# A change to a kernel

A Trainium2 kernel in Tile. Each change is traced through the code before it is run; then its result is given, and at the end why.

## The inputs

From the reference program:

~~~python
kernel_name = 'mk_cond_seq_d1_seqx_r2_b22e02'
~~~

The reference program's inputs, by name, type and shape:

~~~text
x: float32 [2, 2048, 576]
cond_1152: float32 [2, 576]
L0_cond_W_qkv: float32 [576, 1728]
L0_cond_b_qkv: float32 [1728]
L0_cond_W_proj: float32 [576, 576]
L0_cond_b_proj: float32 [576]
L0_cond_W_fc1: float32 [576, 2304]
L0_cond_b_fc1: float32 [2304]
L0_cond_W_fc2: float32 [2304, 576]
L0_cond_b_fc2: float32 [576]
L0_cond_W_ada: float32 [576, 3456]
L0_cond_b_ada: float32 [3456]
~~~

## The kernel

This version passes the check below. Parts that the changes do not touch are left out, as marked.

~~~python
import math
from contextlib import ExitStack
import concourse.bass as bass
import concourse.tile as tile
from concourse import mybir
from concourse.bass import ds, ts
from concourse.masks import make_identity
from concourse._compat import with_exitstack
F32 = mybir.dt.float32
AF = mybir.ActivationFunctionType
ALU = mybir.AluOpType
AX = mybir.AxisListType
PSUM = bass.MemoryType.PSUM
DRAM = bass.MemoryType.DRAM
P = 128
EPS = 1e-06
@with_exitstack
def dit_block_kernel(
    ctx: ExitStack,
    tc: tile.TileContext,
    x: bass.AP,
    cond: bass.AP,
# ... lines 23 to 33 left out
):
    nc = tc.nc
    B, L, C = x.shape
    H = 16
    D = C // H
    FF = w_fc1.shape[1]
    SCALE = D ** (-0.5)
    KC = (C + P - 1) // P
    KL = C - (KC - 1) * P
    CP = KC * P
    QB = 512
    NQB = L // QB
    TB = QB // P
    HA = D + 1
    NF = FF // P
    C2 = C // 2
    HALF = L // 2
    NG = HALF // (2 * P)
    def seq(ins):
        return tc.keep_in_program_order(ins)
    def rows(kc):
        return P if kc < KC - 1 else KL + 1
    def pieces(w):
        return w[0 : (KC - 1) * P].rearrange("(kc p) n -> p kc n", p=P), w[(KC - 1) * P : C]
    const = ctx.enter_context(tc.tile_pool(name="const", bufs=1))
    scratch = ctx.enter_context(tc.tile_pool(name="scratch", bufs=1, space=DRAM))
    qk_d = [scratch.tile([2 * C, L], F32, name=f"qk_d{b}") for b in range(B)]
    v_d = [scratch.tile([L, H * HA], F32, name=f"v_d{b}") for b in range(B)]
    wpr_d = [scratch.tile([C + 1, C], F32, name=f"wpr_d{b}") for b in range(B)]
    w2_d = [scratch.tile([FF, C], F32, name=f"w2_d{b}") for b in range(B)]
    gb_d = [scratch.tile([C], F32, name=f"gb_d{b}") for b in range(B)]
    NB = B * NQB
    o_d = [scratch.tile([C, QB], F32, name=f"o_d{k}") for k in range(NB)]
    sum_d = [scratch.tile([H, QB], F32, name=f"sum_d{k}") for k in range(NB)]
    rec_d = [scratch.tile([H, QB], F32, name=f"rec_d{k}") for k in range(NB)]
    m_d = [scratch.tile([P, TB], F32, name=f"m_d{u}") for u in range(NB * H)]
    ident = const.tile([P, P], F32, name="ident")
    make_identity(nc, ident)
    qscale = const.tile([P, 1], F32, name="qscale")
    nc.vector.memset(qscale, 1.0)
    nc.vector.memset(qscale[0:64, :], SCALE)
    mod = const.tile([P, 4, KC, B], F32, name="mod")
    nc.vector.memset(mod, 0.0)
    nc.vector.memset(mod[KL : KL + 1, :, KC - 1, :], 1.0)
    def stats_of(pool, src, mv, name):
        st = pool.tile([P, 2, nc.vector.BN_STATS_DIM], F32, tag="st", name=f"st_{name}", bufs=4)
        for n in range(2):
            seq(nc.vector.bn_stats(out=st[:, n, :], in_=src[:, ts(n, C2)]))
        seq(nc.vector.bn_aggr(out=mv, in_=st))
    def rstd_of(pool, mvs, name):
        n = mvs.shape[1]
        rs = pool.tile([P, TB], F32, tag="rs", name=f"rs_{name}", bufs=2)
        y = rs[:, :n]
        v = pool.tile([P, TB], F32, tag="va", name=f"va_{name}", bufs=2)[:, :n]
        t = pool.tile([P, TB], F32, tag="te", name=f"te_{name}", bufs=2)[:, :n]
        whole = lambda a: a.bitcast(mybir.dt.int32)
        seq(nc.vector.tensor_scalar_add(v, mvs[:, :, 1], EPS))
        seq(nc.vector.tensor_single_scalar(whole(t), whole(v), 1, op=ALU.arith_shift_right))
# ... lines 92 to 96 left out
        for _ in range(3):
# ... lines 98 to 100 left out
        nm = pool.tile([P, TB], F32, tag="nm", name=f"nm_{name}", bufs=2)
# ... lines 102 to 106 left out
        return rs, nm
    def modulated(dst, pt, norm, kc, b, on_act):
        sc, sh = (mod[:, 2 * norm + i, kc, b : b + 1] for i in range(2))
        if on_act:
            seq(nc.scalar.activation(dst, pt, AF.Identity, bias=sh, scale=sc))
        else:
            seq(nc.vector.tensor_scalar(dst, pt, sc, sh, op0=ALU.mult, op1=ALU.add))
    with ExitStack() as front:
        enter = front.enter_context
        ps_w = enter(tc.tile_pool(name="ps_w", bufs=3, space=PSUM))
        ps_b = enter(tc.tile_pool(name="ps_b", bufs=2, space=PSUM))
        def wide(name):
            return ps_w.tile([P, 2, 512], F32, tag="w", name=name)
        def bank(name):
            return ps_b.tile([P, 512], F32, tag="b", name=name)
        evp = enter(tc.tile_pool(name="ev", bufs=4))
        wq_p = enter(tc.tile_pool(name="wqkv", bufs=1))
        hp = enter(tc.tile_pool(name="h", bufs=2))
        lnp = enter(tc.tile_pool(name="ln", bufs=4))
        ap = enter(tc.tile_pool(name="ada", bufs=1))
        awp = enter(tc.tile_pool(name="ada_w", bufs=2))
        wgp = enter(tc.tile_pool(name="wg", bufs=3))
        c_in = ap.tile([B, CP], F32, name="c_in")
        nc.vector.memset(c_in, 0.0)
        nc.vector.memset(c_in[:, C : C + 1], 1.0)
        c_raw = ap.tile([B, C], F32, name="c_raw")
        seq(nc.sync.dma_start(out=c_raw, in_=cond))
        def load_ada(part):
            cols = ts(part, C)
            wa = awp.tile([P, KC, C], F32, tag="wa", name=f"wa_{part}")
            main, last = pieces(w_ada)
            seq(nc.sync.dma_start(out=wa[:, 0 : KC - 1, :], in_=main[:, :, cols]))
            seq(nc.sync.dma_start(out=wa[0:KL, KC - 1, :], in_=last[:, cols]))
            seq(nc.sync.dma_start(out=wa[KL : KL + 1, KC - 1, :], in_=b_ada[cols].unsqueeze(0)))
            return wa
        def queries_keys_values(b, tb):
            mvs = lnp.tile([P, TB, nc.vector.BN_AGGR_DIM], F32, tag="mv", name=f"mv_{b}_{tb}", bufs=2)
            xts, xns = [], []
            for i in range(TB):
                xt = lnp.tile([P, C], F32, tag="xt", name=f"xt_{b}_{tb}_{i}", bufs=8)
# ... lines 147 to 152 left out
            for i in range(TB):
                xn = lnp.tile([P, CP], F32, tag="xn", name=f"xn_{b}_{tb}_{i}", bufs=6)
# ... lines 155 to 163 left out
            hT = hp.tile([P, KC, QB], F32, tag="hT", name=f"hT_{b}_{tb}")
# ... lines 165 to 170 left out
            for m in range(2 * C // P):
# ... lines 172 to 182 left out
                ev = evp.tile([P, QB], F32, tag="ev", name=f"ev_{b}_{tb}_{m}")
# ... lines 184 to 191 left out
            for i in range(TB):
# ... lines 193 to 205 left out
                vt = evp.tile([P, H, HA], F32, tag="vt", name=f"vt_{b}_{t}", bufs=3)
# ... lines 207 to 219 left out
        w_in = wq_p.tile([P, KC, 3 * C], F32, name="w_in")
        main, last = pieces(w_qkv)
# ... lines 222 to 230 left out
        pt = bank("pt_c")
        for kc in range(KC):
            seq(nc.tensor.transpose(pt[:, ts(kc, B)], c_in[:, ts(kc, P)], ident[:B, :B]))
        cT = ap.tile([P, KC, B], F32, name="cT")
        seq(nc.vector.tensor_copy(cT.rearrange("p k b -> p (k b)"), pt[:, 0 : KC * B]))
        c_bc = ap.tile([P, B, KC, P], F32, name="c_bc")
# ... lines 237 to 268 left out
        def gates(part, made):
            wa = was.pop(part)
            for b in range(B):
# ... lines 272 to 283 left out
                g = ap.tile([P, C], F32, name=f"gate_{part}_{b}")
# ... lines 285 to 291 left out
        def gated(jobs):
            ws = []
            def load(i):
                src, rows_, n = jobs[i][:3]
                w = wgp.tile([P, 3, C], F32, tag="wg_in", name=f"wgi_{i}")
                seq(nc.gpsimd.dma_start(out=w[:rows_, :n, :], in_=src))
                ws.append(w)
# ... lines 299 to 302 left out
            for i, (_, rows_, n, gs, dsts) in enumerate(jobs):
                if i + 2 < len(jobs):
                    load(i + 2)
                for b in range(B):
                    wg = wgp.tile([P, 3, C], F32, tag="wg", name=f"wg_{i}_{b}")
# ... lines 308 to 316 left out
        def later():
# ... lines 318 to 329 left out
            half = [ap.tile([P, C], F32, name=f"half_{b}") for b in range(B)]
            for b in range(B):
                seq(nc.vector.tensor_scalar_mul(half[b], g2[b], 0.5))
                r = ap.tile([1, C], F32, name=f"b2_{b}")
# ... lines 334 to 375 left out
        for _ in rest:
            pass
    NU = NB * H
    with ExitStack() as main_part:
        pool = lambda name, bufs, **kw: main_part.enter_context(
            tc.tile_pool(name=name, bufs=bufs, **kw)
        )
        ps_s = pool("ps_s", 2, space=PSUM)
        ps_f = pool("ps_f", 2, space=PSUM)
# ... lines 385 to 387 left out
        np_ = pool("n", 2)
        bp = pool("blk", 2)
        mp = pool("mlp", 2)
        xp = pool("xn", 4)
        class Unit:
            def __init__(self, u):
                self.u = u
                self.blk, self.h = divmod(u, H)
                self.b, self.qb = divmod(self.blk, NQB)
                self.es = {}
            def load_keys(self):
                u, b, h = self.u, self.b, self.h
                self.kT = kp.tile([P, HALF], F32, tag="kT", name=f"kT_{u}")
                self.qT = kp.tile([P, QB], F32, tag="qT", name=f"qT_{u}")
                for i in range(2):
                    at = ds(64 * i, D)
                    seq(
                        nc.sync.dma_start(
                            out=self.kT[at, :], in_=qk_d[b][ds(C + h * D, D), ts(i, HALF)]
                        )
                    )
                    seq(
                        nc.sync.dma_start(
                            out=self.qT[at, :], in_=qk_d[b][ds(h * D, D), ts(self.qb, QB)]
                        )
                    )
            def load_values(self):
                self.v = kp.tile([P, L // P * HA + 64 - HA], F32, tag="v", name=f"v_{self.u}")
                nt = L // P * HA
                seq(nc.vector.memset(self.v[:, nt:], 0.0))
                seq(
                    nc.sync.dma_start(
                        out=self.v[:, :nt].rearrange("p (t e) -> p t e", e=HA),
                        in_=v_d[self.b].rearrange("(t p) e -> p t e", p=P)[
                            :, :, ds(self.h * HA, HA)
                        ],
                    )
                )
            def scores(self, g):
                e = ep.tile([P, 2, 2, QB], F32, tag="e", name=f"e_{self.u}_{g}")
                self.es[g] = e
                tiles = []
                for j in range(2):
                    s = ps_s.tile([P, 2, 512], F32, tag="s", name=f"s_{self.u}_{g}_{j}")
                    for i in range(2):
                        at = ds(64 * i, D)
                        for c in range(2):
                            seq(
                                nc.tensor.matmul(
                                    s[ts(c, 64), i, :],
                                    lhsT=self.kT[at, ds((2 * g + j) * P + 64 * c, 64)],
                                    rhs=self.qT[at, :],
                                    start=True,
                                    stop=True,
                                )
                            )
                    tiles.append(s)
                return tiles
            def keep(self, g, tiles):
                for j, s in enumerate(tiles):
                    seq(nc.scalar.copy(self.es[g][:, j], s))
            def maxima(self, g):
                e = self.es[g].rearrange("p j i n -> p (j i n)")
                top = lambda out, x, y: seq(nc.vector.tensor_max(out, x, y))
                if g == 0:
                    return
                if g == 1:
                    self.acc = np_.tile([P, 4 * QB], F32, tag="acc", name=f"acc_{self.u}", bufs=1)
                    top(self.acc, self.es[0].rearrange("p j i n -> p (j i n)"), e)
                    return
                a = self.acc
                if g < NG - 1:
                    top(a, a, e)
                    return
                h = 2 * QB
                top(a[:, :h], a[:, :h], a[:, h:])
                top(a[:, :QB], a[:, :QB], a[:, QB:h])
                top(a[:, h:], e[:, :h], e[:, h:])
                top(a[:, h : h + QB], a[:, h : h + QB], a[:, h + QB :])
                self.am = a[:, :QB]
                top(self.am, a[:, :QB], a[:, h : h + QB])
            def turn(self):
                self.pt = bank(f"mt_{self.u}").rearrange("p (i n) -> p i n", i=TB)
                for i in range(TB):
                    seq(
                        nc.tensor.transpose(
                            self.pt[:, i, :],
                            self.am.rearrange("p (n i) -> p i n", i=TB)[:, i, :],
                            ident,
                        )
                    )
            def across(self):
                mx = np_.tile([P, TB], F32, tag="mx", name=f"mx_{self.u}")
                seq(nc.vector.tensor_reduce(out=mx, in_=self.pt, op=ALU.max, axis=AX.X))
                seq(nc.sync.dma_start(out=m_d[self.u], in_=mx))
                self.m = np_.tile([P, QB], F32, tag="m", name=f"m_{self.u}")
                flat = m_d[self.u].rearrange("p i -> (p i)")
                seq(nc.sync.dma_start(out=self.m, in_=flat.partition_broadcast(P)))
            def less(self, g):
                e = self.es[g].rearrange("p j i n -> p (j i) n")
                m = self.m.unsqueeze(1).to_broadcast([P, 4, QB])
                seq(nc.vector.tensor_sub(e, e, m))
            def exps(self, g):
                e = self.es[g].rearrange("p j i n -> p (j i n)")
                seq(nc.scalar.activation(e, e, AF.Exp))
            def weigh(self, g):
                if g == 0:
                    self.av = ps_v.tile([P, 2, 512], F32, tag="av", name=f"av_{self.u}")
                e = self.es.pop(g)
                for j in range(2):
                    for r in range(2):
                        for i in range(2):
                            c = 2 * g + j
                            seq(
                                nc.tensor.matmul(
                                    self.av[ts(i, 64), r, :],
                                    lhsT=self.v[ts(r, 64), ds((c + i * (HALF // P)) * HA, 64)],
                                    rhs=e[ts(r, 64), j, i, :],
                                    start=(c == 0),
                                    stop=(c == HALF // P - 1),
                                )
                            )
            def take(self):
                self.up = np_.tile([P, QB], F32, tag="up", name=f"up_{self.u}", bufs=1)
                seq(nc.scalar.copy(self.up, self.av[:, 0, :]))
                seq(nc.vector.tensor_add(self.up, self.up, self.av[:, 1, :]))
            def store(self):
                o = np_.tile([P, QB], F32, tag="o", name=f"o_{self.u}", bufs=1)
                seq(nc.scalar.copy(o[:HA, :], self.up[64 : 64 + HA, :]))
                seq(nc.vector.tensor_add(o[:HA, :], o[:HA, :], self.up[:HA, :]))
                seq(nc.sync.dma_start(out=o_d[self.blk][ts(self.h, D), :], in_=o[1:HA, :]))
                seq(nc.sync.dma_start(out=sum_d[self.blk][ds(self.h, 1), :], in_=o[0:1, :]))
        NT3 = 3
        state = {"wpr": None, "turn": 0}
        flat_rows = lambda t: t.rearrange("h (a x) -> (h a) x", x=H * QB // P)
        def bank(name):
            return ps_f.tile([P, 512], F32, tag="f", name=name)
        def room(name):
            if not state["busy"]:
                state["turn"] += 1
                if state["turn"] % 3:
                    t = ps_s.tile([P, 2, 512], F32, tag="s", name=name)
                    return [t[:, n, :] for n in range(2)]
            return [bank(f"{name}_{n}") for n in range(2)]
        def load_cols(key, w, bias, lo, n):
            t = mp.tile([P, KC, 2 * P], F32, tag="w1", name=f"w1_{key}_{lo}")
            main, last = pieces(w)
            cols = ds(lo, n)
            seq(nc.gpsimd.dma_start(out=t[:, 0 : KC - 1, :n], in_=main[:, :, cols]))
            seq(nc.gpsimd.dma_start(out=t[0:KL, KC - 1, :n], in_=last[:, cols]))
            seq(
                nc.gpsimd.dma_start(out=t[KL : KL + 1, KC - 1, :n], in_=bias[cols].unsqueeze(0))
            )
            return t
        def load_square(key, src):
            if state["wpr"] is None or state["wpr"][0] != key:
                t = bp.tile([P, KC, C], F32, tag="wpr", name=f"wpr_{key}", bufs=1)
                rest, bias = src
                main = rest[0 : (KC - 1) * P].rearrange("(kc p) n -> p kc n", p=P)
                seq(nc.gpsimd.dma_start(out=t[:, 0 : KC - 1, :], in_=main))
                seq(nc.gpsimd.dma_start(out=t[0:KL, KC - 1, :], in_=rest[(KC - 1) * P : C]))
                seq(nc.gpsimd.dma_start(out=t[KL : KL + 1, KC - 1, :], in_=bias))
                state["wpr"] = (key, t)
            return state["wpr"][1]
        def load_x(key, b, qb):
            xs = []
            for i in range(TB):
                t = bp.tile([P, C], F32, tag="x2", name=f"x2_{key}_{i}", bufs=6)
                seq(nc.gpsimd.dma_start(out=t, in_=x[b, ts(qb * TB + i, P), :]))
                xs.append(t)
            return xs
        def normed(key, xs, mvs):
            xns, by = [], []
            def make(lo, hi):
                if not by:
                    by.extend(rstd_of(bp, mvs, key))
                rs, nm = by
                for i in range(lo, hi):
                    xn = xp.tile([P, CP], F32, tag="xn", name=f"xn_{key}_{i}")
                    seq(nc.vector.memset(xn[:, C:CP], 0.0))
                    seq(
                        nc.scalar.activation(
                            xn[:, 0:C], xs[i], AF.Identity,
                            bias=nm[:, i : i + 1], scale=rs[:, i : i + 1],
                        )
                    )
                    xns.append(xn)
            half = TB // 2
            return xns, [lambda: make(0, half), lambda: make(half, TB)]
        def turned(key, xns, norm, b):
            h2 = bp.tile([P, KC, QB], F32, tag="big", name=f"h_{key}")
            state["h"] = h2
            for kc in range(0, KC, 2):
                n = min(2, KC - kc)
                pt = room(f"pt_{key}_{kc}")
                for j in range(n):
                    for i in range(TB):
                        seq(
                            nc.tensor.transpose(
                                pt[j][:, ts(i, P)], xns[i][:, ts(kc + j, P)], ident
                            )
                        )
                def take(kc=kc, n=n, pt=pt):
                    for j in range(n):
                        modulated(h2[:, kc + j, :], pt[j], norm, kc + j, b, True)
                yield 0.5 * n, take
        made = {}
        def tokens(b, tb):
            key = f"q{b}_{tb}"
            xs = load_x(key, b, tb)
            mvs = bp.tile([P, TB, nc.vector.BN_AGGR_DIM], F32, tag="mv", name=f"mv_{key}")
            yield
            yield
            for i in range(0, TB, 2):
                stats_of(bp, xs[i], mvs[:, i, :], f"{key}_{i}")
                stats_of(bp, xs[i + 1], mvs[:, i + 1, :], f"{key}_{i + 1}")
                yield
            made[key], steps = normed(key, xs, mvs)
            for f in steps:
                f()
                yield
        def projections(b, tb):
            key = f"q{b}_{tb}"
            wv = load_square("v", (w_qkv[:, 2 * C :], b_qkv[2 * C :].unsqueeze(0)))
            pairs = [(m, min(2, 2 * C // P - m)) for m in range(0, 2 * C // P, 2)]
            ws = {m: load_cols(key, w_qkv, b_qkv, m * P, n * P) for m, n in pairs[:2]}
            yield from turned(key, made.pop(key), 0, b)
            hT = state["h"]
            for at, (m, n) in enumerate(pairs):
                w = ws.pop(m)
                ev = mp.tile([P, 2, QB], F32, tag="gT", name=f"ev_{key}_{m}", bufs=5)
                for j in range(n):
                    if j == 0:
                        pq = room(f"pq_{key}_{m}") if not state["busy"] else [bank(f"pq_{key}_{m}")]
                    elif len(pq) == j:
                        pq.append(bank(f"pq_{key}_{m}_{j}"))
                    for kc in range(KC):
                        seq(
                            nc.tensor.matmul(
                                pq[j],
                                lhsT=w[: rows(kc), kc, ts(j, P)],
                                rhs=hT[: rows(kc), kc, :],
                                start=(kc == 0),
                                stop=(kc == KC - 1),
                            )
                        )
                    def take(m=m, n=n, j=j, src=pq[j], ev=ev):
                        by = SCALE if m + j < C // P else qscale if m + j == C // P else 1.0
                        seq(nc.scalar.activation(ev[:, j, :], src, AF.Copy, scale=by))
                        if j == n - 1:
                            to = qk_d[b][ds(m * P, n * P), ts(tb, QB)]
                            seq(
                                nc.gpsimd.dma_start(
                                    out=to.rearrange("(j p) q -> p j q", p=P), in_=ev[:, :n, :]
                                )
                            )
                    if j == n - 1 and at + 2 < len(pairs):
                        m2, n2 = pairs[at + 2]
                        ws[m2] = load_cols(key, w_qkv, b_qkv, m2 * P, n2 * P)
                    yield 4.27, take
            for i in range(TB):
                pv = room(f"pv_{key}_{i}")
                for n in range(2):
                    for kc in range(KC):
# ... lines 652 to 660 left out
                def take(i=i, pv=pv):
                    t = mp.tile([P, 2 * QB], F32, tag="gT", name=f"vt_{key}_{i}", bufs=5)
                    vt = t[:, : H * HA].rearrange("p (n h e) -> p n h e", n=2, h=H // 2)
                    seq(nc.vector.memset(vt[:, :, :, 0:1], 1.0))
                    for n in range(2):
                        src = pv[n][:, :C2].rearrange("p (h d) -> p h d", d=D)
                        seq(nc.scalar.copy(vt[:, n, :, 1:HA], src))
                    seq(
                        nc.gpsimd.dma_start(
                            out=v_d[b][ts(tb * TB + i, P), :], in_=t[:, : H * HA]
                        )
                    )
                if i == TB - 1 and tb == NQB - 1:
                    squares(0)
                yield 4.95, take
        outs = {}
        later = []
        def flush():
            for f in later:
                f()
            later.clear()
        def squares(k):
            b = k // NQB
            return load_square(f"p{b}", (wpr_d[b][0:C], wpr_d[b][C : C + 1]))
        def gather(k):
            sums = bp.tile([P, H * QB // P], F32, tag="sums", name=f"sums_{k}")
            seq(nc.gpsimd.dma_start(out=sums, in_=flat_rows(sum_d[k])))
            oT = bp.tile([P, KC, QB], F32, tag="big", name=f"oT_{k}")
# ... lines 689 to 703 left out
            for kc in range(KC + 2):
                if kc < KC:
                    m = P if kc < KC - 1 else KL
                    r = bp.tile([P, C], F32, tag="r", name=f"r_{k}_{kc}", bufs=3)[:, :QB]
                    f = kc * P
                    while f < kc * P + m:
                        n = min(D - f % D, kc * P + m - f)
                        seq(
# ... lines 712 to 722 left out
        begun = {}
        def load_w1(k, f):
            return load_cols(f"b{k}", w_fc1, b_fc1, f * P, 2 * P)
        def begin(k):
            b, qb = divmod(k, NQB)
            oT = outs.pop(k)
            wpr = squares(k)
            x2s = load_x(f"b{k}", b, qb)
            w1s = {f: load_w1(k, f) for f in (0, 2)}
            gb = bp.tile([P, C], F32, tag="r", name=f"gb_{k}", bufs=3)
            seq(nc.gpsimd.dma_start(out=gb, in_=gb_d[b].partition_broadcast(P)))
            mvs = bp.tile([P, TB, nc.vector.BN_AGGR_DIM], F32, tag="mv", name=f"mv2_{k}")
            xns, steps = normed(f"b{k}", x2s, mvs)
            begun[k] = (x2s, w1s, xns, steps, gb)
            for i in range(TB):
                po = room(f"po_{k}_{i}")
                for n in range(2):
                    for kc in range(KC):
                        seq(
                            nc.tensor.matmul(
                                po[n][:, :C2],
                                lhsT=oT[: rows(kc), kc, ts(i, P)],
                                rhs=wpr[: rows(kc), kc, ts(n, C2)],
                                start=(kc == 0),
                                stop=(kc == KC - 1),
                            )
                        )
                def residual(i=i, po=po):
                    for n in range(2):
                        to = x2s[i][:, ts(n, C2)]
                        seq(nc.vector.tensor_add(to, po[n][:, :C2], to))
                    stats_of(bp, x2s[i], mvs[:, i, :], f"2_{k}_{i}")
                yield 4.95, residual
            if k + 1 < NB and (k + 1) // NQB != b:
                squares(k + 1)
        def block(k):
            b, qb = divmod(k, NQB)
            if k not in begun:
                yield from begin(k)
                for f in begun[k][3]:
                    yield 0.0, f
            x2s, w1s, xns, _, gb = begun.pop(k)
            extra = [
                lambda i=i: seq(nc.vector.tensor_add(x2s[i], x2s[i], gb)) for i in range(TB)
            ]
            w2m = w2_d[b].rearrange("(f p) n -> p f n", p=P)
            w2s = {}
            def load_w2(f):
                t = mp.tile([P, 2, C], F32, tag="w2", name=f"w2_{k}_{f}", bufs=NF // NT3 // 2)
                seq(nc.gpsimd.dma_start(out=t, in_=w2m[:, f : f + 2, :]))
                w2s[f] = t
            for f in range(0, NF // NT3, 2):
                load_w2(f)
            yield from turned(f"b{k}", xns, 1, b)
            h2 = state["h"]
            per = NF // NT3
            gTs = {}
            def up_to(f):
                w1 = w1s.pop(f)
                gT = mp.tile([P, 2, QB], F32, tag="gT", name=f"gT_{k}_{f}", bufs=5)
                gTs[f] = gT
                pf = [] if state["busy"] else room(f"pf_{k}_{f}")
                for j in range(2):
                    if len(pf) == j:
                        pf.append(bank(f"pf_{k}_{f}_{j}"))
                    for kc in range(KC):
                        seq(
                            nc.tensor.matmul(
                                pf[j],
                                lhsT=w1[: rows(kc), kc, ts(j, P)],
                                rhs=h2[: rows(kc), kc, :],
                                start=(kc == 0),
                                stop=(kc == KC - 1),
                            )
                        )
                    def first(j=j, src=pf[j]):
                        seq(nc.scalar.copy(gT[:, j, :], src))
                        if j == 0:
                            if extra:
                                extra.pop(0)()
                            return
                        t = mp.tile([P, 2, QB], F32, tag="th", name=f"th_{k}_{f}", bufs=1)
                        seq(nc.scalar.activation(t, gT, AF.Square, scale=0.044715**0.5))
                        seq(
                            nc.vector.scalar_tensor_tensor(
                                t, t, 1.0, gT, op0=ALU.add, op1=ALU.mult
                            )
                        )
                        def second():
                            seq(nc.scalar.activation(t, t, AF.Tanh, scale=(2.0 / math.pi) ** 0.5))
                            seq(
                                nc.vector.scalar_tensor_tensor(
                                    gT, t, 1.0, gT, op0=ALU.add, op1=ALU.mult
                                )
                            )
                        later.append(second)
                    if j == 1 and f + 4 < NF:
                        w1s[f + 4] = load_w1(k, f + 4)
                    yield 4.27, first
            def down(part):
                f0 = part * per
                for i in range(TB):
                    py = room(f"py_{k}_{part}_{i}")
                    for n in range(2):
                        for j in range(per):
                            f = f0 + j
                            seq(
                                nc.tensor.matmul(
                                    py[n][:, :C2],
                                    lhsT=gTs[f - f % 2][:, f % 2, ts(i, P)],
                                    rhs=w2s[f - f % 2][:, f % 2, ts(n, C2)],
                                    start=(j == 0),
                                    stop=(j == per - 1),
                                )
                            )
                    def add(i=i, py=py):
                        for n in range(2):
                            to = x2s[i][:, ts(n, C2)]
                            seq(nc.vector.tensor_add(to, py[n][:, :C2], to))
                        if part == NT3 - 1:
                            seq(
                                nc.gpsimd.dma_start(
                                    out=out[b, ts(qb * TB + i, P), :], in_=x2s[i]
                                )
                            )
                    if i == TB - 1:
                        for f in range(f0 + per, min(NF, f0 + 2 * per), 2):
                            load_w2(f)
                    yield 5.94, add
            for f in range(0, NF, 2):
                yield from up_to(f)
                if f and f % per == 0:
                    yield from down(f // per - 1)
            flush()
            last = down(NT3 - 1)
            yield next(last)
            yield next(last)
            steps = []
            if len(work) > 1 and work[1][2] == k + 1 and work[1][0] is None:
                yield from begin(k + 1)
                steps = list(begun[k + 1][3])
            for cost, add in last:
                def both(add=add, f=steps.pop(0) if steps else None):
                    add()
                    if f is not None:
                        f()
                yield cost, both
        units = [Unit(u) for u in range(NU)]
        AHEAD = NG + 3
        RATE = 2.66
        work = [[tokens(1, tb), projections(1, tb), None] for tb in range(NQB)]
        credit = 12.0
        state["busy"] = True
        units[0].load_keys()
        while work[0][0] is not None:
            if next(work[0][0], 0) == 0:
                work[0][0] = None
        def advance():
            for item in work[:2]:
                if item[0] is not None:
                    if next(item[0], 0) == 0:
                        item[0] = None
                    return
        def fill(floor):
            nonlocal credit
            credit = min(credit + RATE, 20.0)
            advance()
            while work and credit > floor:
                if work[0][0] is not None:
                    break
                step = next(work[0][1], None)
                if step is None:
                    work.pop(0)
                    continue
                credit -= step[0]
                return step
            return 0.0, None
        turning = None
        for G in range(-AHEAD, NU * NG + 1):
# ... lines 902 to 908 left out
            if tiles:
                units[su].keep(sg, tiles)
            cost, done = fill(-8.0 if G < 0 or g % 2 == 0 else RATE)
            lu, lg = divmod(G + 1, NG)
            if 0 <= G + 1 < NU * NG:
                units[lu].less(lg)
                units[lu].exps(lg)
            if tiles:
                units[su].maxima(sg)
                if sg == NG - 1:
                    turning = units[su]
            flush()
            if done is not None:
                done()
            if 0 <= G < NU * NG:
                units[u].weigh(g)
            if turning is not None and sg != NG - 1:
                turning.turn()
                turning.across()
                turning = None
            if 0 <= G < NU * NG and g == NG - 1:
                units[u].take()
                def store(done=units[u]):
                    done.store()
                    if done.h == H - 1:
                        k = done.blk
                        work.append([gather(k), block(k), k])
                later.append(store)
        state["busy"] = False
        while work:
# ... lines 939 to 942 left out
            _, done = fill(0.0)
            if done is not None:
                done()
_INS = [
    "x",
# ... lines 948 to 959 left out
_OUTS = [((2, 2048, 576), "float32")]
def kernel(**inputs):
# ... lines 962 to 968 left out
    for name in _INS:
        a = _np.ascontiguousarray(inputs[name])
        arrays[f"in_{name}_dram"] = a
        args.append(
            nc.dram_tensor(
# ... lines 974 to 976 left out
    for i, (shape, dtype) in enumerate(_OUTS):
        dt = _mybir.dt.from_np(_np.dtype(dtype))
        args.append(nc.dram_tensor(f"out_{i}_dram", shape, dt, kind="ExternalOutput").ap())
# ... lines 980 to 985 left out
~~~

## The check

Each version is built for the chip and then run in the instruction-level simulator with its race detector on. The run must end, and the outputs must be finite and agree with the reference within bounds. A version can fail by a data race, a semaphore race, a deadlock, NaN or inf, wrong values, a read of memory that it has not written, or a refusal by the build. The simulator fills memory that was never written with NaN and refuses most reads of bytes that still belong to an earlier tile. Tile gives a tile its slot at its first write; tiles of one tag take their slots in the order in which the code first writes them, while other ready work may be reordered; a deadlock over slots is found when the kernel is built. The race detector takes semaphore waits and drains, with what follows from them, as order. Queue order serves between TensorE's matmuls and transposes, except in the row-tile case below; on another engine it does not order a compute instruction's write after an earlier compute instruction's read, whatever the distance. It also counts as data races, when nothing orders them, two engines on one PSUM bank and 32-partition quadrant, reads included; two matmuls from different row tiles of one tiling mode into one bank and quadrant; and two Pool instructions in which different Q7 cores both read or both write the same 16 partitions, the cores being counted from each operand's start partition. A wait on an engine's compute instruction covers its earlier compute instructions. Most reads of SBUF or PSUM bytes last written under another tensor's name are refused, padding included.

## Change 1, to the kernel above

~~~diff
--- before.py
+++ after.py
@@ -447,25 +447,18 @@
                 for j, s in enumerate(tiles):
                     seq(nc.scalar.copy(self.es[g][:, j], s))
             def maxima(self, g):
-                e = self.es[g].rearrange("p j i n -> p (j i n)")
+                one, two = (self.es[g][:, j].rearrange("p i n -> p (i n)") for j in range(2))
                 top = lambda out, x, y: seq(nc.vector.tensor_max(out, x, y))
                 if g == 0:
-                    return
-                if g == 1:
-                    self.acc = np_.tile([P, 4 * QB], F32, tag="acc", name=f"acc_{self.u}", bufs=1)
-                    top(self.acc, self.es[0].rearrange("p j i n -> p (j i n)"), e)
+                    self.acc = np_.tile([P, 2 * QB], F32, tag="acc", name=f"acc_{self.u}", bufs=1)
+                    top(self.acc, one, two)
                     return
                 a = self.acc
-                if g < NG - 1:
-                    top(a, a, e)
-                    return
-                h = 2 * QB
-                top(a[:, :h], a[:, :h], a[:, h:])
-                top(a[:, :QB], a[:, :QB], a[:, QB:h])
-                top(a[:, h:], e[:, :h], e[:, h:])
-                top(a[:, h : h + QB], a[:, h : h + QB], a[:, h + QB :])
-                self.am = a[:, :QB]
-                top(self.am, a[:, :QB], a[:, h : h + QB])
+                top(a, a, one)
+                top(a, a, two)
+                if g == NG - 1:
+                    self.am = a[:, :QB]
+                    top(self.am, a[:, :QB], a[:, QB:])
             def turn(self):
                 self.pt = bank(f"mt_{self.u}").rearrange("p (i n) -> p i n", i=TB)
                 for i in range(TB):
@@ -522,13 +515,13 @@
         flat_rows = lambda t: t.rearrange("h (a x) -> (h a) x", x=H * QB // P)
         def bank(name):
             return ps_f.tile([P, 512], F32, tag="f", name=name)
-        def room(name):
+        def room(name, n=2):
             if not state["busy"]:
                 state["turn"] += 1
                 if state["turn"] % 3:
                     t = ps_s.tile([P, 2, 512], F32, tag="s", name=name)
-                    return [t[:, n, :] for n in range(2)]
-            return [bank(f"{name}_{n}") for n in range(2)]
+                    return [t[:, i, :] for i in range(2)]
+            return [bank(f"{name}_{i}") for i in range(n)]
         def load_cols(key, w, bias, lo, n):
             t = mp.tile([P, KC, 2 * P], F32, tag="w1", name=f"w1_{key}_{lo}")
             main, last = pieces(w)
@@ -552,7 +545,7 @@
         def load_x(key, b, qb):
             xs = []
             for i in range(TB):
-                t = bp.tile([P, C], F32, tag="x2", name=f"x2_{key}_{i}", bufs=6)
+                t = bp.tile([P, C], F32, tag="x2", name=f"x2_{key}_{i}", bufs=8)
                 seq(nc.gpsimd.dma_start(out=t, in_=x[b, ts(qb * TB + i, P), :]))
                 xs.append(t)
             return xs
@@ -576,21 +569,17 @@
             return xns, [lambda: make(0, half), lambda: make(half, TB)]
         def turned(key, xns, norm, b):
             h2 = bp.tile([P, KC, QB], F32, tag="big", name=f"h_{key}")
-            state["h"] = h2
-            for kc in range(0, KC, 2):
-                n = min(2, KC - kc)
-                pt = room(f"pt_{key}_{kc}")
-                for j in range(n):
-                    for i in range(TB):
-                        seq(
-                            nc.tensor.transpose(
-                                pt[j][:, ts(i, P)], xns[i][:, ts(kc + j, P)], ident
-                            )
-                        )
-                def take(kc=kc, n=n, pt=pt):
-                    for j in range(n):
-                        modulated(h2[:, kc + j, :], pt[j], norm, kc + j, b, True)
-                yield 0.5 * n, take
+            def piece(kc):
+                pt = room(f"pt_{key}_{kc}", 1)[0]
+                for i in range(TB):
+                    seq(nc.tensor.transpose(pt[:, ts(i, P)], xns[i][:, ts(kc, P)], ident))
+                return 0.5, lambda: modulated(h2[:, kc, :], pt, norm, kc, b, True)
+            return h2, [lambda kc=kc: piece(kc) for kc in range(KC)]
+        lights = []
+        ready = {}
+        def lit():
+            while lights:
+                yield lights.pop(0)()
         made = {}
         def tokens(b, tb):
             key = f"q{b}_{tb}"
@@ -611,41 +600,14 @@
             wv = load_square("v", (w_qkv[:, 2 * C :], b_qkv[2 * C :].unsqueeze(0)))
             pairs = [(m, min(2, 2 * C // P - m)) for m in range(0, 2 * C // P, 2)]
             ws = {m: load_cols(key, w_qkv, b_qkv, m * P, n * P) for m, n in pairs[:2]}
-            yield from turned(key, made.pop(key), 0, b)
-            hT = state["h"]
-            for at, (m, n) in enumerate(pairs):
-                w = ws.pop(m)
-                ev = mp.tile([P, 2, QB], F32, tag="gT", name=f"ev_{key}_{m}", bufs=5)
-                for j in range(n):
-                    if j == 0:
-                        pq = room(f"pq_{key}_{m}") if not state["busy"] else [bank(f"pq_{key}_{m}")]
-                    elif len(pq) == j:
-                        pq.append(bank(f"pq_{key}_{m}_{j}"))
-                    for kc in range(KC):
-                        seq(
-                            nc.tensor.matmul(
-                                pq[j],
-                                lhsT=w[: rows(kc), kc, ts(j, P)],
-                                rhs=hT[: rows(kc), kc, :],
-                                start=(kc == 0),
-                                stop=(kc == KC - 1),
-                            )
-                        )
-                    def take(m=m, n=n, j=j, src=pq[j], ev=ev):
-                        by = SCALE if m + j < C // P else qscale if m + j == C // P else 1.0
-                        seq(nc.scalar.activation(ev[:, j, :], src, AF.Copy, scale=by))
-                        if j == n - 1:
-                            to = qk_d[b][ds(m * P, n * P), ts(tb, QB)]
-                            seq(
-                                nc.gpsimd.dma_start(
-                                    out=to.rearrange("(j p) q -> p j q", p=P), in_=ev[:, :n, :]
-                                )
-                            )
-                    if j == n - 1 and at + 2 < len(pairs):
-                        m2, n2 = pairs[at + 2]
-                        ws[m2] = load_cols(key, w_qkv, b_qkv, m2 * P, n2 * P)
-                    yield 4.27, take
-            for i in range(TB):
+            if key not in ready:
+                ready[key] = turned(key, made.pop(key), 0, b)
+                lights.extend(ready[key][1])
+            yield from lit()
+            hT = ready.pop(key)[0]
+            def next_ready():
+                return len(work) > 1 and work[1][0] is None
+            def values(i):
                 pv = room(f"pv_{key}_{i}")
                 for n in range(2):
                     for kc in range(KC):
@@ -658,7 +620,7 @@
                                 stop=(kc == KC - 1),
                             )
                         )
-                def take(i=i, pv=pv):
+                def take():
                     t = mp.tile([P, 2 * QB], F32, tag="gT", name=f"vt_{key}_{i}", bufs=5)
                     vt = t[:, : H * HA].rearrange("p (n h e) -> p n h e", n=2, h=H // 2)
                     seq(nc.vector.memset(vt[:, :, :, 0:1], 1.0))
@@ -670,9 +632,57 @@
                             out=v_d[b][ts(tb * TB + i, P), :], in_=t[:, : H * HA]
                         )
                     )
-                if i == TB - 1 and tb == NQB - 1:
-                    squares(0)
-                yield 4.95, take
+                return 4.95, take
+            last = tb == NQB - 1
+            if last:
+                for i in range(TB):
+                    step = values(i)
+                    if i == TB - 1:
+                        squares(0)
+                    yield step
+            steps = []
+            for at, (m, n) in enumerate(pairs):
+                w = ws.pop(m)
+                ev = mp.tile([P, 2, QB], F32, tag="gT", name=f"ev_{key}_{m}", bufs=5)
+                for j in range(n):
+                    pq = room(f"pq_{key}_{m}_{j}", 1)[0]
+                    for kc in range(KC):
+                        seq(
+                            nc.tensor.matmul(
+                                pq,
+                                lhsT=w[: rows(kc), kc, ts(j, P)],
+                                rhs=hT[: rows(kc), kc, :],
+                                start=(kc == 0),
+                                stop=(kc == KC - 1),
+                            )
+                        )
+                    def take(m=m, n=n, j=j, src=pq, ev=ev, f=steps.pop(0) if steps else None):
+                        by = SCALE if m + j < C // P else qscale if m + j == C // P else 1.0
+                        seq(nc.scalar.activation(ev[:, j, :], src, AF.Copy, scale=by))
+                        if j == n - 1:
+                            to = qk_d[b][ds(m * P, n * P), ts(tb, QB)]
+                            seq(
+                                nc.gpsimd.dma_start(
+                                    out=to.rearrange("(j p) q -> p j q", p=P), in_=ev[:, :n, :]
+                                )
+                            )
+                        if f is not None:
+                            f()
+                    if j == n - 1 and at + 2 < len(pairs):
+                        m2, n2 = pairs[at + 2]
+                        ws[m2] = load_cols(key, w_qkv, b_qkv, m2 * P, n2 * P)
+                    yield 4.27, take
+                if last and at + 3 == len(pairs) and next_ready():
+                    yield from begin(0)
+                    steps = list(begun[0][1])
+            if last:
+                return
+            for i in range(TB):
+                yield values(i)
+                if i == 0 and next_ready():
+                    to = f"q{b}_{tb + 1}"
+                    ready[to] = turned(to, made.pop(to), 0, b)
+                    lights.extend(ready[to][1])
         outs = {}
         later = []
         def flush():
@@ -704,7 +714,7 @@
             for kc in range(KC + 2):
                 if kc < KC:
                     m = P if kc < KC - 1 else KL
-                    r = bp.tile([P, C], F32, tag="r", name=f"r_{k}_{kc}", bufs=3)[:, :QB]
+                    r = bp.tile([P, QB], F32, tag="r", name=f"r_{k}_{kc}", bufs=3)
                     f = kc * P
                     while f < kc * P + m:
                         n = min(D - f % D, kc * P + m - f)
@@ -728,12 +738,9 @@
             oT = outs.pop(k)
             wpr = squares(k)
             x2s = load_x(f"b{k}", b, qb)
-            w1s = {f: load_w1(k, f) for f in (0, 2)}
-            gb = bp.tile([P, C], F32, tag="r", name=f"gb_{k}", bufs=3)
-            seq(nc.gpsimd.dma_start(out=gb, in_=gb_d[b].partition_broadcast(P)))
             mvs = bp.tile([P, TB, nc.vector.BN_AGGR_DIM], F32, tag="mv", name=f"mv2_{k}")
             xns, steps = normed(f"b{k}", x2s, mvs)
-            begun[k] = (x2s, w1s, xns, steps, gb)
+            begun[k] = (x2s, steps, xns)
             for i in range(TB):
                 po = room(f"po_{k}_{i}")
                 for n in range(2):
@@ -759,12 +766,10 @@
             b, qb = divmod(k, NQB)
             if k not in begun:
                 yield from begin(k)
-                for f in begun[k][3]:
+                for f in begun[k][1]:
                     yield 0.0, f
-            x2s, w1s, xns, _, gb = begun.pop(k)
-            extra = [
-                lambda i=i: seq(nc.vector.tensor_add(x2s[i], x2s[i], gb)) for i in range(TB)
-            ]
+            x2s, _, xns = begun.pop(k)
+            w1s = {f: load_w1(k, f) for f in (0, 2)}
             w2m = w2_d[b].rearrange("(f p) n -> p f n", p=P)
             w2s = {}
             def load_w2(f):
@@ -773,32 +778,38 @@
                 w2s[f] = t
             for f in range(0, NF // NT3, 2):
                 load_w2(f)
-            yield from turned(f"b{k}", xns, 1, b)
-            h2 = state["h"]
+            if k not in ready:
+                ready[k] = turned(f"b{k}", xns, 1, b)
+                lights.extend(ready[k][1])
+            yield from lit()
+            h2 = ready.pop(k)[0]
+            gb = xp.tile([P, CP], F32, tag="xn", name=f"gb_{k}")[:, :C]
+            seq(nc.gpsimd.dma_start(out=gb, in_=gb_d[b].partition_broadcast(P)))
+            extra = [
+                lambda i=i: seq(nc.vector.tensor_add(x2s[i], x2s[i], gb)) for i in range(TB)
+            ]
             per = NF // NT3
             gTs = {}
             def up_to(f):
                 w1 = w1s.pop(f)
                 gT = mp.tile([P, 2, QB], F32, tag="gT", name=f"gT_{k}_{f}", bufs=5)
                 gTs[f] = gT
-                pf = [] if state["busy"] else room(f"pf_{k}_{f}")
                 for j in range(2):
-                    if len(pf) == j:
-                        pf.append(bank(f"pf_{k}_{f}_{j}"))
+                    pf = room(f"pf_{k}_{f}_{j}", 1)[0]
                     for kc in range(KC):
                         seq(
                             nc.tensor.matmul(
-                                pf[j],
+                                pf,
                                 lhsT=w1[: rows(kc), kc, ts(j, P)],
                                 rhs=h2[: rows(kc), kc, :],
                                 start=(kc == 0),
                                 stop=(kc == KC - 1),
                             )
                         )
-                    def first(j=j, src=pf[j]):
+                    def first(j=j, src=pf):
                         seq(nc.scalar.copy(gT[:, j, :], src))
                         if j == 0:
-                            if extra:
+                            if f and extra:
                                 extra.pop(0)()
                             return
                         t = mp.tile([P, 2, QB], F32, tag="th", name=f"th_{k}_{f}", bufs=1)
@@ -853,20 +864,21 @@
                 yield from up_to(f)
                 if f and f % per == 0:
                     yield from down(f // per - 1)
-            flush()
-            last = down(NT3 - 1)
-            yield next(last)
-            yield next(last)
             steps = []
             if len(work) > 1 and work[1][2] == k + 1 and work[1][0] is None:
                 yield from begin(k + 1)
-                steps = list(begun[k + 1][3])
-            for cost, add in last:
+                steps = list(begun[k + 1][1])
+            flush()
+            ahead = bool(steps)
+            for i, (cost, add) in enumerate(down(NT3 - 1)):
                 def both(add=add, f=steps.pop(0) if steps else None):
                     add()
                     if f is not None:
                         f()
                 yield cost, both
+                if i == 1 and ahead:
+                    ready[k + 1] = turned(f"b{k + 1}", begun[k + 1][2], 1, (k + 1) // NQB)
+                    lights.extend(ready[k + 1][1])
         units = [Unit(u) for u in range(NU)]
         AHEAD = NG + 3
         RATE = 2.66
@@ -887,7 +899,8 @@
             nonlocal credit
             credit = min(credit + RATE, 20.0)
             advance()
-            while work and credit > floor:
+            cost, dones = 0.0, []
+            while work and credit > floor and len(dones) < 2 and cost < 1.0:
                 if work[0][0] is not None:
                     break
                 step = next(work[0][1], None)
@@ -895,9 +908,9 @@
                     work.pop(0)
                     continue
                 credit -= step[0]
-                return step
-            return 0.0, None
-        turning = None
+                cost += step[0]
+                dones.append(step[1])
+            return cost, dones
         for G in range(-AHEAD, NU * NG + 1):
             u, g = divmod(G, NG)
             su, sg = divmod(G + AHEAD, NG)
@@ -908,24 +921,31 @@
             tiles = units[su].scores(sg) if su < NU else None
             if tiles:
                 units[su].keep(sg, tiles)
-            cost, done = fill(-8.0 if G < 0 or g % 2 == 0 else RATE)
+            cu, cg = divmod(G - 1 + AHEAD, NG)
+            chain = cg == NG - 1 and 0 <= cu < NU
+            cost, dones = fill(99.0 if chain else -8.0 if G < 0 or g % 2 == 0 else RATE)
+            if g % 2 and not dones:
+                for _ in range(1 if chain else 2):
+                    if lights:
+                        cost, done = lights.pop(0)()
+                        credit -= cost
+                        dones.append(done)
             lu, lg = divmod(G + 1, NG)
+            if tiles and lg == 0:
+                units[su].maxima(sg)
             if 0 <= G + 1 < NU * NG:
                 units[lu].less(lg)
                 units[lu].exps(lg)
-            if tiles:
-                units[su].maxima(sg)
-                if sg == NG - 1:
-                    turning = units[su]
-            flush()
-            if done is not None:
-                done()
             if 0 <= G < NU * NG:
                 units[u].weigh(g)
-            if turning is not None and sg != NG - 1:
-                turning.turn()
-                turning.across()
-                turning = None
+            if chain:
+                units[cu].turn()
+                units[cu].across()
+            if tiles and lg != 0:
+                units[su].maxima(sg)
+            flush()
+            for done in dones:
+                done()
             if 0 <= G < NU * NG and g == NG - 1:
                 units[u].take()
                 def store(done=units[u]):
@@ -940,8 +960,10 @@
             flush()
             while work[0][0] is not None:
                 advance()
-            _, done = fill(0.0)
-            if done is not None:
+            _, dones = fill(0.0)
+            if lights and not dones[0:1]:
+                dones.append(lights.pop(0)()[1])
+            for done in dones:
                 done()
 _INS = [
     "x",
~~~

### Trace

1. Hunks, in the diff's order.
- `maxima`: `acc` shrinks from 4·QB to 2·QB and is built from g = 0.
- `room` gains `n`. While busy it returns `n` banks of tag "f" (`ps_f`, 2 slots).
- `load_x`: tag "x2" goes from 6 to 8 buffers.
- `turned` becomes a list of KC closures, `piece(kc)`, each with its own bank. `lights`, `ready` and `lit` are new.
- `projections`: takes `hT` from `ready`, makes values first in the last trip, and may run `begin(0)` early.
- `gather`: tag "r" narrows to QB. `gb` moves to tag "xn" of `xp` (4 slots).
- `begin`/`block`: w1 loads move into `block`, and `begin(k + 1)` runs before the last `down`.
- `fill`: may take up to two steps and returns a list `dones`.
- Main loop: `chain`, light pops, and a new order of `weigh`, `turn`, `maxima` and `dones`. The tail loop follows suit.

2. Sizes. `_OUTS` gives L = 2048 and C = 576, so H = 16, D = 36, KC = 5, KL = 64, QB = 512, TB = 4, NQB = 4, NG = 4 and AHEAD = 7. SBUF per partition: x2 gains 2·2304 = 4608 bytes, acc loses 4096, and r loses 3·256 = 768. The net change is −256 bytes, so space closes.

3. Are `maxima`, `turn` and `less` still in the right order? For unit u, the scores with sg = 3 come at G = 4u − 4, and `am` is written there. At G = 4u − 3, `cg` is 3, so `chain` holds and `units[cu].turn()` reads `am`. The first `less` is at G = 4u − 1, after `across`. The next unit's first `acc` write falls at G = 4u − 3, where lg = 2, so it is emitted after `turn`. The single "acc" buffer is freed by a read already in the program. Both inputs of each max are SBUF tiles starting at partition 0. This closes.

4. Could `turn` want a third "f" bank while two undrained steps hold the two slots? In a chain trip `fill(99.0)` takes nothing, since credit is capped at 20. With g = 1 the light loop then takes one (`range(1 if chain else 2)`). One light bank plus `mt` makes two, so this closes.

5. `gb` in tag "xn": four xn tiles of block k, then `gb_k` after `yield from lit()` has emitted their transposes, then four xn tiles of block k + 1. The fourth of those needs `gb_k` released. Its readers are the four `extra` adds, popped at f = 2, 4, 6 and 8. NF is not printed as a number, but the part boundaries put `begin(k + 1)` after every `up_to`. With at least five values of f this closes. FF's value itself is in the inputs.

6. Does the new `fill` keep producer before consumer? The transposes are emitted when `piece` is called. The write of `h2[:, kc, :]` is inside the returned lambda, which runs only later, in `for done in dones: done()`. The matmuls of a projection are emitted inside `next(work[0][1], None)`, that is, during `fill`. A light and a matmul step taken in one `fill` would therefore be emitted in the wrong order.

7. First trips by hand. The loop before G drains `tokens(1, 0)`, so `work[0][0]` is None. Credit is 12.
- G = −7: `chain` is false, because cu = −1. The floor is −8 since G < 0. `projections(1, 0)` starts, fills `lights` with 5 closures and yields piece 0 (cost 0.5, one done). The condition `len(dones) < 2 and cost < 1.0` still holds, so piece 1 follows and cost is 1.0. The loop stops. Both modulations then run and write h2 rows 0 and 1.
- G = −6: pieces 2 and 3, likewise.
- G = −5: cu = 0, cg = 1, so no chain, and the floor is −8. Credit is about 16. Piece 4 is taken: cost 0.5, one done. The loop condition is 1 < 2 and 0.5 < 1.0, with ample credit, so it asks for another step.

8. What is that second step at G = −5? `lights` is empty, so `lit` ends and `hT = ready.pop(key)[0]`. tb = 0 is not `last`, so the `pairs` loop runs with m = 0, j = 0. It emits, for kc = 0..4, `nc.tensor.matmul(pq, lhsT=w[: rows(kc), kc, ts(j, P)], rhs=hT[: rows(kc), kc, :], ...)`. At kc = 4, rows(4) is 65, and partitions 0..64 of `hT[:, 4, :]` are read. The only writer of that row is the lambda of piece 4, still waiting in `dones`. `fill` returns only after the matmul is emitted.

9. Could something else have written these bytes? The main loop's light pop needs `not dones`, and `dones` was non-empty at G = −7, −6 and −5, so it took no piece. `hT` is "big", a fresh tile of `bp` whose rows 0..3 are written by now. There is no memset of it. This is the first "big" tile written, because `gather(0)` waits for unit 15's store.

10. Does Tile repair the order? Its dependencies follow the traced order. The modulation is traced after the matmul, so it is a write after a read and waits for the matmul. The matmul has no writer to wait for on row 4. TensorE therefore reads 65 partitions × 2 KiB that are unwritten or still carry a front-part tile's data. Step 7 makes this certain: no timing enters the Python generators.

11. Is there a slot cycle at that point that the build would meet first? At G = −5 the banks are pt of piece 4 and pq, two in number. Those of pieces 2 and 3 were released by modulations already emitted. The new write after read waits on a matmul that waits only on earlier work. No cycle shows here.

12. The same slip recurs wherever an odd last light shares a `fill` with the next step, such as `up_to(0)` in a block reading `h2`. The old code escaped it, since `fill` returned after one step.

13. Remaining places, briefly. In `block` without an early `begin`, the two zero-cost steps fill `dones` to 2 and stop, so the xn tiles are written before the transposes. With `ahead`, the `both` of i = 0 and 1 have run before `turned` is queued. x2's 8 slots hold two blocks of four. Parts of `gather` are left out and not judged.

14. Weighing: the one firm fault is step 8, met in the third trip of the main loop, where the matmul reads the fifth row of `hT` ahead of its write. The simulator should refuse the read as unwritten or as another tile's bytes. NaN further on is the less likely label, and a slot deadlock at build is a small remainder. The forecast is a failure by a bad read.

Verdict before the run: it reads memory that it has not written, or goes out of bounds (chance of passing: 4 in 100).

### Result

The version deadlocked.

~~~text
DeadlockException: Deadlock detected!
Tile pv_q1_3_0_1_4395 (needed by I-4401, InstMatmult from kernel.py::615) is waiting for a slot of tag 'f' of pool 'ps_f' (bufs=2); all of that tag's slots are held by pt_q1_3_4_0_4389, pv_q1_3_0_0_4394.
If the tiles on a line above must be live at the same time, raise bufs= for their tag or give some of them another tag.
  line 1002, in kernel: with _tile.TileContext(nc) as tc:
~~~

## Trying a fix

The message says that the matmul into `pv_q1_3_0_1` lacks an 'f' slot, since `pt_q1_3_4_0` and `pv_q1_3_0_0` hold both. `projections(1, 3)` is the `last` trip, so `values(0)`, with two banks from `room`, follows the lights. When one `fill` takes `piece(4)`, costing 0.5, `len(dones) < 2 and cost < 1.0` still lets it ask for another step. That makes three banks, while the modulation that frees the first is traced only from `dones`, after the matmuls. The slip is that of steps 6, 8 and 12; here it meets the slot count first. A repair can end the fill once the last light is taken. The loop condition is the place, because it also mends `hT` in every projection and `h2` before `up_to(0)`.

~~~diff
--- before.py
+++ after.py
@@ -901,5 +901,5 @@
             advance()
             cost, dones = 0.0, []
-            while work and credit > floor and len(dones) < 2 and cost < 1.0:
+            while work and credit > floor and len(dones) < 2 and cost < 1.0 and (lights or not dones):
                 if work[0][0] is not None:
                     break
~~~

After a light, another step is asked for only while `lights` is non-empty, and that step is again a light with one bank. The projection or `values` step then comes a trip later, after the modulation is traced, so both the slot cycle and the early read close. The two zero-cost steps of a block now take a trip each. The risk is that shifted pacing, or left-out lines of `gather`, exposes another slot cycle or race; the printed counts show none. Chance of passing: 82 in 100.

The patched version passed the check.

The run confirms that ending `fill` at the last light closes the deadlock, and the passing run met no early read; the patched version was not run on a chip. The patch cures the fault by restoring the order of take before next step. It gives up pairing that light with the following step. It also splits the two zero-cost steps, though only in a block that did not run `begin` early. Pairs of lights remain. No run tested the other hunks alone.

## Why change 1 failed

The deciding rule is that a bank is free for another tile only once its last reader has been emitted and has run, and that tiles of one tag are first written in code order. It comes from the check's text, from the message's "all of that tag's slots are held by" and from `ps_f = pool("ps_f", 2, space=PSUM)`. The operands of the matmuls in `values` are among the left-out lines. If they read every row of `hT`, as the printed projection matmuls do, the cycle closes firmly: the modulation of piece 4 writes a row that the matmuls into `pv_q1_3_0_1`, traced before it, read. It waits for them, and they wait for the bank it would free. Before the change, `return step` left `fill` after one step, so each take was emitted before the next step asked for a bank. The message does not give the G of the trip.

On a chip. The build stops while the instructions are being ordered, so no program exists and nothing reaches a chip.

The trace in hindsight. Step 11 holds for G = −5 but was too narrow: "No cycle shows here" was tested only there, where the step after piece 4 takes one bank. Step 12 extended the slip to `up_to(0)` but never to the last projection, where `if last:` puts `values(0)` straight after `yield from lit()` and `room` takes its default of two. Step 4 counted banks for `turn` alone.

Step 14 went wrong: it ranked by trip and called a slot deadlock "a small remainder", but a slot deadlock anywhere stops the build, so it comes before any simulated read.

Step 7's credit is carried into "about 16" at G = −5, which should be 17.98 (12 + 3·2.66 − 2); this is harmless. Step 8's fault, a matmul emitted before `hT`'s fifth row is written, follows from the code but was not run. The patched version lacks it, since no step follows the last light within one `fill`.

To carry over. When a scheduling helper may take several steps before their drains are emitted, add up the slots of each tag over every group of steps it can join, including the last trip's different order, and check that no step reads what an undrained one has still to write. Weigh a slot deadlock anywhere in the program ahead of faults that only the simulator would meet.
